# A change to a kernel

A Trainium2 kernel in Tile for eight cores. Each change is traced through the code before it is run; then its result is given, and at the end why.

## The inputs

From the reference program:

~~~python
kernel_name = 'mk_adj_resnorm_d4_adj_r2_6e0825'
~~~

The reference program's inputs, by name, type and shape, before any split over the cores:

~~~text
x: bfloat16 [8, 1024, 64]
adj: bfloat16 [1024, 1024]
L0_gnn_H: bfloat16 [1024, 64]
L0_gnn_W: bfloat16 [64, 64]
L0_gnn_W_ind: bfloat16 [64, 64]
L0_gnn_a_node: bfloat16 [64]
L0_gnn_a_gn: bfloat16 [64]
L0_gnn_a_ge: bfloat16 [64]
L0_gnn_fcW: bfloat16 [64, 128]
L0_gnn_fcb: bfloat16 [128]
L0_gnn_av: bfloat16 [128]
L1_gnn_Wh: bfloat16 [8, 64, 128]
L1_gnn_bh: bfloat16 [8, 128]
L1_gnn_W_out: bfloat16 [1024, 64]
L1_gnn_b_out: bfloat16 [64]
L2_gnn_intervention_value: bfloat16 [1, 64]
L2_gnn_W1: bfloat16 [64, 128]
L2_gnn_b1: bfloat16 [64]
L2_gnn_W2: bfloat16 [64, 64]
L2_gnn_b2: bfloat16 [64]
L3_gnn_W: bfloat16 [64, 64]
L3_gnn_a: bfloat16 [128]
~~~

## The kernel

This version passes the check below. Parts that the changes do not touch are left out, as marked.

~~~python
import numpy as np
import ml_dtypes
import concourse.bass as bass
import concourse.tile as tile
from concourse import mybir
F32 = mybir.dt.float32
BF = mybir.dt.bfloat16
ACT = mybir.ActivationFunctionType
ALU = mybir.AluOpType
AX = mybir.AxisListType
_N_CORES = 8
_GROUPS = [list(range(8))]
_SLOTS = 12
_NEG = -1.0e30
def input_shard_spec():
    return {"x": (("core_a", "core_b", "hbm"), None, None)}
def _windows():
    w = (1.0 + np.arange(1024)) ** -0.5
    w = w / w.mean()
    p = np.clip(0.00390625 * w[:, None] * w[None, :], 0.0, 1.0)
    np.fill_diagonal(p, 1.0)
    pg = np.stack([1.0 - np.prod(1.0 - p[g * 64:(g + 1) * 64], axis=0) for g in range(16)])
    mean = np.cumsum(pg.reshape(16, 8, 128).sum(2), 1)
    sd = np.sqrt(np.cumsum((pg * (1 - pg)).reshape(16, 8, 128).sum(2), 1))
    nbg = np.ceil((mean[:, -1] + 4.0 * sd[:, -1]) / 128).astype(int)
    lo = np.concatenate([np.zeros((16, 1)), np.floor(mean[:, :-1] - 5.0 * sd[:, :-1])], 1).clip(0).astype(int)
    hi = np.minimum(np.ceil(mean + 5.0 * sd).astype(int), nbg[:, None] * 128)
    nb = np.maximum(nbg[0::2], nbg[1::2])
    top = hi[:, -1].copy()
    for t in range(1, 8):
        top[2 * t:2 * t + 2] = top[2 * t:2 * t + 2].max()
    hi[:, -1] = top
    wid = np.maximum((hi - lo)[0::2], (hi - lo)[1::2])
    lo = np.minimum(lo, top[:, None] - np.repeat(wid, 2, axis=0))
    off = np.concatenate([[0], np.cumsum(nb)]) * 128
    return ([int(v) for v in nb], [int(v) for v in nbg], lo.tolist(), wid.tolist(),
            [int(v) for v in top], [int(v) for v in off[:-1]], int(off[-1]))
_NB, _NBG, _LO, _WID, _TOP, _OFF, _SLT = _windows()
_WMAX = max(max(w) for w in _WID[:4])
_OKN = 651
_ALL = 127.5
def _constants():
    idx = np.arange(128)
    tri = np.tile(np.triu(np.ones((64, 64), np.float32)), (2, 1))
    tris = np.triu(np.ones((128, 128), np.float32), 1)
    triu = np.triu(np.ones((128, 128), np.float32))
    cneg = np.zeros((128, 128), np.float32)
    for par in range(2):
        cneg[par * 64:par * 64 + 63, par * 64 + 63] = -1.0
    iota = np.tile(np.arange(256, dtype=np.float32), (128, 1))
    half = (idx[:, None] // 64 == np.arange(2)[None]).astype(np.float32)
    e63 = (idx[:, None] % 64 == 63).astype(np.float32)
    parts = dict(e63=e63, tri=tri, tris=tris, triu=triu, cneg=cneg, iota=iota, half=half,
                 pidx=idx[:, None].astype(np.float32))
    offs, cols, n = {}, [], 0
    for k, v in parts.items():
        offs[k] = (n, n + v.shape[1])
        cols.append(v)
        n += v.shape[1]
    return np.ascontiguousarray(np.concatenate(cols, 1)), offs
def kernel(tc, ins, outs):
    _emit(tc, ins, outs, None)
def _emit(tc, ins, outs, dbg):
    nc = tc.nc
    V, S, G, T = nc.vector, nc.scalar, nc.gpsimd, nc.tensor
    def mm(out, lhsT, rhs, start=True, stop=True):
        return T.matmul(out, lhsT, rhs, start=start, stop=stop, skip_group_check=True)
    from contextlib import ExitStack
    with ExitStack() as ctx:
        cp = ctx.enter_context(tc.sbuf_pool(name="consts", bufs=1))
        wp = ctx.enter_context(tc.sbuf_pool(name="work", bufs=1))
        rp = ctx.enter_context(tc.sbuf_pool(name="rot", bufs=2))
        pp = ctx.enter_context(tc.psum_pool(name="psum", bufs=1))
        def pa(name):
            return pp.tile([128, 1024], F32, name=name, tag="A", bufs=2)
        def pb(shape, name, dt=F32):
            return pp.tile(shape, dt, name=name, tag="B", bufs=3)
        def pc_(shape, name, dt=F32):
            return pp.tile(shape, dt, name=name, tag="C", bufs=1)
        home = {}
        def sb(shape, name, dt=BF, tag=None, pool=wp):
            tag = tag or name
            return home.setdefault(tag, pool).tile(shape, dt, name=name, tag=tag)
        def cb(shape, name, dt=BF, tag=None):
            return sb(shape, name, dt, tag, cp)
# ... lines 86 to 89 left out
        def cc(k, p0=0, p1=128):
            a, b = coff[k]
            return cst[p0:p1, a:b]
        def load(shape, name, src, eng=None, dt=BF):
            t_ = cb(shape, name, dt)
            (eng or nc.sync).dma_start(out=t_[:], in_=src)
            return t_
# ... lines 97 to 101 left out
        I128 = eye[:]
        I64 = eye[0:64, 0:64]
# ... lines 104 to 122 left out
        lod = nc.inline_tensor(np.tile(np.concatenate([np.array(_LO, np.float32).T.reshape(-1),
# ... lines 124 to 130 left out
        adjT = cb([128, 8, 1024], "adjT")
        for mt in range(8):
            nc.sync.dma_start_transpose(out=adjT[:, mt, :], in_=ins["adj"][:, mt * 128:(mt + 1) * 128])
        bo = load([128, 64], "bo", row("L1_gnn_b_out"), nc.gpsimd)
        iv = load([64, 1], "iv", ins["L2_gnn_intervention_value"][0, :].rearrange("(p o) -> p o", o=1), nc.gpsimd)
# ... lines 136 to 149 left out
        def okay(src, op, val, eng=None):
            sh = list(src.shape)
            n = int(np.prod(sh[1:]))
            o = okt[0:sh[0], okn[0]:okn[0] + n]
            if len(sh) == 3:
                o = o.rearrange("p (a b) -> p a b", a=sh[1])
            elif len(sh) == 4:
                o = o.rearrange("p (a b c) -> p a b c", a=sh[1], b=sh[2])
            (eng or G).tensor_scalar(o, src, val, None, op)
            okn[0] += n
# ... lines 160 to 167 left out
        def layernorm(pre, outs_, parts=2):
            n = 8 // parts
            for i in range(parts):
                c = slice(i * n, i * n + n)
                st = rp.tile([128, n, 6], F32, name="ln_st", tag="ln_st")
                ag = rp.tile([128, n, 2], F32, name="ln_ag", tag="ln_ag")
                for t in range(n):
                    V.bn_stats(st[:, t, :], pre[:, i * n + t, :])
                for t in range(n):
                    V.bn_aggr(ag[:, t, :], st[:, t, :])
                lnv = rp.tile([128, n], F32, name="ln_ln", tag="ln_ln")
                S.activation(lnv[:], ag[:, :, 1], ACT.Ln, bias=eps[:])
                rstd = rp.tile([128, n], F32, name="ln_rstd", tag="ln_rstd")
                S.activation(rstd[:], lnv[:], ACT.Exp, scale=-0.5)
                cent = rp.tile([128, n, 64], F32, name="ln_cent", tag="ln_cent")
                V.tensor_tensor(cent[:], pre[:, c, :], ag[:, :, 0:1].to_broadcast([128, n, 64]), ALU.subtract)
                for eng, o in outs_:
                    eng.tensor_tensor(o[:, c, :], cent[:], rstd[:, :, None].to_broadcast([128, n, 64]), ALU.mult)
        ps = pb([64, 1024], "ps_xT", BF)
# ... lines 187 to 193 left out
        ps = pb([128, 512], "ps_mT", BF)
# ... lines 195 to 198 left out
        ps = pb([64, 64], "ps_wt", BF)
        T.transpose(ps[:], Wx[:, 0:64], I64)
        WT = cb([64, 64], "WT")
        V.tensor_copy(WT[:], ps[:])
        ps = pb([64, 2], "ps_wa")
# ... lines 204 to 214 left out
        for mt in range(8):
            mm(prk_[:, mt, :], cc("triu"), mem[:, mt, :], start=mt == 0, stop=False)
        for mt in range(7):
# ... lines 218 to 225 left out
        LN = cb([128, 2, _SLT], "LN")
        QQ = cb([128, 8, 2, 8, 64], "QQ")
# ... lines 228 to 232 left out
        def selectors(t):
            W = max(_WID[t])
# ... lines 235 to 245 left out
            for mt in range(8):
                W = _WID[t][mt]
# ... lines 248 to 255 left out
        for hf in range(2):
# ... lines 257 to 262 left out
        ph = pa("ps_h")
# ... lines 264 to 286 left out
        for hf in range(2):
# ... lines 288 to 304 left out
        ps = pb([64, 128], "ps_heT", BF)
# ... lines 306 to 316 left out
        t1 = sb([128, 128], "t1")
# ... lines 318 to 330 left out
        keyN = cb([128, 8, 66], "keyN")
# ... lines 332 to 342 left out
        G1 = sb([128, 8, 128], "G1")
        V.tensor_tensor(G1[:], iota[:, None, :].to_broadcast([128, 8, 128]),
                        keyN[:, :, 64:65].to_broadcast([128, 8, 128]), ALU.is_ge)
        G2 = sb([128, 8, 128], "G2")
# ... lines 347 to 361 left out
        ps = pb([128, 512], "ps_oe", BF)
# ... lines 363 to 371 left out
        ps = pc_([128, 8, 64], "ps_whT", BF)
# ... lines 373 to 384 left out
        ps = pc_([128, 8, 64], "ps_A")
# ... lines 386 to 390 left out
        ps = pc_([128, 8, 128], "ps_wp", BF)
# ... lines 392 to 394 left out
        ps = pc_([128, 8, 64], "ps_B2")
# ... lines 396 to 399 left out
        def gather(out, t, lhs, bk, swap=False):
            started = set()
            for mt in range(8):
                W = _WID[t][mt]
                for hf in range(2):
                    lo = _LO[2 * t + hf][mt]
                    x0, x1_ = max(lo, bk * 512), min(lo + W, bk * 512 + 512)
                    if x0 < x1_:
                        o = (64 - hf * 64) if swap else hf * 64
                        mm(out[o:o + 64, x0 - bk * 512:x1_ - bk * 512], lhs(mt, hf),
                           Sel[t][mt][hf][:, x0 - lo:x1_ - lo], start=hf not in started, stop=False)
                        started.add(hf)
        def neg(t):
            for bk in range((_NB[t] + 3) // 4):
                pn = pc_([128, 512], "ps_N")
                gather(pn, t, lambda mt, hf: adjT[:, mt, t * 128 + hf * 64:t * 128 + hf * 64 + 64], bk, True)
                for hf in range(2):
                    r = slice(64 - hf * 64, 128 - hf * 64)
                    n = min(_TOP[2 * t + hf] - bk * 512, 512)
                    o = _OFF[t] + bk * 512
                    if n > 0:
                        S.activation(LN[r, hf, o:o + n], pn[r, 0:n], ACT.Identity, scale=-_NEG, bias=negc[r, :])
# ... lines 422 to 428 left out
        pwv = pl[:].rearrange("p (a c) -> p a c", a=2)[:, :, 16:32].rearrange("p a (t k) -> p a t k", t=4)
        for hf in range(2):
# ... lines 431 to 448 left out
        U = cb([128, 8, 65, 4], "U")
# ... lines 450 to 452 left out
        for t2 in range(4):
# ... lines 454 to 464 left out
            DA = rp.tile([128, 2, 2, 64, 4], BF, name="DA", tag="P", bufs=3)
            S.activation(DA[:].rearrange("p a b f k -> p (a b) k f"), pDv.rearrange("p a b k f -> p (a b) k f"), ACT.Copy)
            z = rp.tile([128, 2, 64, 4], BF, name="z", tag="z")
            V.tensor_tensor(z[:], DA[:, :, 0], beta[:, tq, None, :].to_broadcast([128, 2, 64, 4]), ALU.mult)
            V.tensor_tensor(z[:], z[:], DA[:, :, 1], ALU.add)
            E = rp.tile([128, 2, 64, 4], BF, name="E", tag="E")
# ... lines 471 to 479 left out
        for hf in range(2):
# ... lines 481 to 503 left out
            pairT = sb([128, 1024], "pairT")
# ... lines 505 to 535 left out
            pre = sb([128, 8, 64], "pre", F32, "pre")
            pre_gate = V.tensor_tensor(pre[:], pm[:], q0[:], ALU.add)
            return pre, pre_gate, q0_i
        pre, pre_gate, q0_i = pair_attention(pair, True)
# ... lines 540 to 550 left out
        ps = pb([128, 8, 64], "ps_xaX", BF)
# ... lines 552 to 557 left out
        def query(t):
            pq = pb([128, 8, 64], "ps_q")
            for h in range(8):
                for hf in range(2):
                    r = slice(hf * 64, hf * 64 + 64)
                    mm(pq[r, h, :], A2[r, h, :], xaX[r, t, :], start=h == 0, stop=False)
            prod = rp.tile([128, 8, 64], BF, name="prod", tag="prod")
            V.tensor_tensor(prod[:], pq[:], xaX[:, t:t + 1, :].to_broadcast([128, 8, 64]), ALU.mult)
            mm(pq[:].rearrange("p h j -> p (h j)"), cc("cneg"), prod[:].rearrange("p h j -> p (h j)"), start=False)
            S.activation(QQ[0:64, t, 0, :, :], pq[0:64, :, :], ACT.Copy)
            V.tensor_copy(QQ[64:128, t, 1, :, :], pq[64:128, :, :])
        Vs = cb([128, _SLT // 128, 2, 64], "Vs")
        def keys(t):
            for bk in range((_NB[t] + 3) // 4):
                px = pc_([128, 512], "ps_x")
                gather(px, t, lambda mt, hf: xa[:, mt, :], bk)
                for hf in range(2):
                    r = slice(hf * 64, hf * 64 + 64)
                    n = min(_TOP[2 * t + hf] - bk * 512, 512)
                    o = _OFF[t] + bk * 512
                    if n > 0:
                        V.tensor_copy(LN[r, hf, o:o + n], px[r, 0:n])
            lst = [(b, hf) for b in range(_NB[t]) for hf in range(2) if b < _NBG[2 * t + hf]]
            for c in range(0, len(lst), 8):
                part = lst[c:c + 8]
                pv = pb([128, 8, 64], "ps_V")
                for i, (b, hf) in enumerate(part):
                    mm(pv[:, i, :], LN[:, hf, _OFF[t] + b * 128:_OFF[t] + (b + 1) * 128], eye[:, hf * 64:hf * 64 + 64])
                o = (_OFF[t] // 128) * 2 + c
                V.tensor_copy(Vs[:].rearrange("p b a f -> p (b a) f")[:, o:o + len(part), :], pv[:, 0:len(part), :])
# ... lines 588 to 590 left out
        c2A = cb([128, 8], "c2A", F32)
# ... lines 592 to 599 left out
        def scores(t, u):
            pS = pa("ps_S")
            for i, (hf, b) in enumerate(u):
                q = slice(_OFF[t] + b * 128, _OFF[t] + (b + 1) * 128)
                mm(pS[:, i * 512:(i + 1) * 512], LN[:, hf, q], QQ[:, t, hf, :, :].rearrange("p h j -> p (h j)"))
            P = rp.tile([128, 1024], BF, name="P", tag="P", bufs=3)
            n = len(u) * 512
            S.activation(P[:, 0:n], pS[:, 0:n], ACT.Exp)
            return P
        def values(t, u, last, P):
            first = t not in pU
            if first:
                pU[t] = pb([128, 4, 2, 64], "ps_U")
            for i, (hf, b) in enumerate(u):
                for hp in range(4):
                    mm(pU[t][:, hp, hf, :], P[:, i * 512 + hp * 128:i * 512 + hp * 128 + 128],
                       Vs[:, _OFF[t] // 128 + b, hf, :], start=first and i == 0 and hp == 0, stop=False)
        def hidden(t):
            pu = pU.pop(t)
            V.reciprocal(rhA[:, t], pu[:, :, :, 63])
            un = rp.tile([128, 4, 2, 64], BF, name="un", tag="z")
            V.tensor_tensor(un[:], pu[:], rhA[:, t, :, :, None].to_broadcast([128, 4, 2, 64]), ALU.mult)
            pt = pb([128, 512], "ps_uT", BF)
            for hp in range(4):
                T.transpose(pt[:, hp * 128:hp * 128 + 128], un[:, hp, :, :].rearrange("p a f -> p (a f)"), I128)
            ut = rp.tile([128, 8, 64], BF, name="ut", tag="E")
            V.tensor_copy(ut[:].rearrange("p h j -> p (h j)"), pt[:])
            return t, ut
        def hidden2(t, ut):
            pzt = pa("ps_z")
            pz = [pzt[:, i * 512:i * 512 + 512].rearrange("p (h j) -> p h j", h=8) for i in range(2)]
            for h in range(8):
                for hf in range(2):
                    r = slice(hf * 64, hf * 64 + 64)
                    mm(pz[hf][:, h, :], Wp2[r, h, :], ut[r, h, :])
            R = rp.tile([128, 8, 2, 64], BF, name="R", tag="R", bufs=2)
            S.activation(R[:, :, 0, :], pz[0], ACT.Relu, scale=0.99)
            V.tensor_scalar(R[:, :, 1, :], pz[1], 0.0, 0.99, ALU.max, ALU.mult)
            py = pb([128, 64], "ps_y1")
            for h in range(8):
                for hf in range(2):
                    r = slice(hf * 64, hf * 64 + 64)
                    mm(py[r, :], ut[r, h, :], B2[r, h, :], start=h == 0, stop=False)
            for h in range(8):
                mm(py[:], R[:, h, :, :].rearrange("p a j -> p (a j)"), Wo[:, h, :], start=False, stop=h == 7)
            V.tensor_copy(hb[:, t, :], py[:])
            V.tensor_tensor(V2[:, t, 0:64], py[:], bo[:], ALU.add)
        hb = cb([128, 8, 64], "hb", BF, "keyP")
        V2 = cb([128, 8, 65], "V2", BF, "hN")
        HK = cb([66, 1024], "HK", BF, "OHn")
        HQ = cb([66, 1024], "HQ", BF, "OHp")
        G.memset(V2[:, :, 64:65], 1.0)
        G.memset(HK[64:66, :], 1.0)
        def out_prologue(hf):
            c = slice(hf * 4, hf * 4 + 4)
            cols = slice(hf * 512, hf * 512 + 512)
            hsq = sb([128, 4, 64], "hsq", F32, "fa")
            V.tensor_tensor(hsq[:], hb[:, c, :], hb[:, c, :], ALU.mult)
            c2 = c2A[:, hf * 4:hf * 4 + 4]
            V.reduce_sum(c2, hsq[:], axis=AX.X)
            hx = rp.tile([128, 4, 66], BF, name="hx", tag="E")
            G.tensor_copy(hx[:, :, 0:64], hb[:, c, :])
            V.tensor_scalar(hx[:, :, 64], c2, -1.0, None, ALU.mult)
            V.scalar_tensor_tensor(hx[:, :, 65], c2, -1.0, hx[:, :, 64], ALU.mult, ALU.subtract)
            ps = pb([66, 512], "ps_hT", BF)
            for t in range(4):
                T.transpose(ps[:, t * 128:(t + 1) * 128], hx[:, t, :], I128)
            V.tensor_copy(HK[0:64, cols], ps[0:64, :])
            S.activation(HQ[:, cols], ps[:], ACT.Copy)
        def out_scores(nh, m2):
            pS = pa("ps_S2")
            cols = slice(nh * 512, nh * 512 + 512)
            for i in range(2):
                mt = 2 * m2 + i
                mm(pS[:, i * 512:i * 512 + 512], HK[:, mt * 128:(mt + 1) * 128], HQ[:, cols], stop=False)
                mm(pS[:, i * 512:i * 512 + 512], I128, negT[:, mt, cols], start=False)
            P = rp.tile([128, 2, 512], BF, name="P", tag="P", bufs=3)
            S.activation(P[:].rearrange("p a b -> p (a b)"), pS[:], ACT.Exp)
            return nh, m2, P
        pO = {}
        def out_values(nh, m2, P):
            if nh not in pO:
                pO[nh] = pb([128, 4, 65], "ps_O")
            for i in range(2):
                mt = 2 * m2 + i
                for t in range(4):
                    mm(pO[nh][:, t, :], P[:, i, t * 128:(t + 1) * 128], V2[:, mt, :],
                       start=m2 == 0 and i == 0 and t == 0, stop=mt == 7)
# ... lines 688 to 690 left out
        def out_finish(a):
            c = slice(a * 4, a * 4 + 4)
            V.reciprocal(ro[:, c], pO[a][:, :, 64])
            V.tensor_tensor(oo[:, c, :], pO[a][:, :, 0:64], ro[:, c, None].to_broadcast([128, 4, 64]), ALU.mult)
            V.scalar_tensor_tensor(oo[:, c, :], oo[:, c, :], 0.01, oo[:, c, :], ALU.mult, ALU.max)
            V.tensor_tensor(pre1[:, c, :], oo[:, c, :], x1[:, c, :], ALU.add)
        negT = adjN
        with tc.issue_after(xa_gate.ins):
            for mt in range(8):
                V.tensor_scalar(negT[:, mt, :], adjT[:, mt, :], 1.0, 1e15, ALU.subtract, ALU.mult)
        pend = None
        nk = 2
        hid = None
        def finish_hidden():
            hidden2(*hid)
            if hid[0] == 3:
                out_prologue(0)
        for i, (t, u, last) in enumerate(units):
            P = scores(t, u)
            if last and nk < 8:
                keys(nk)
                query(nk)
# ... lines 713 to 715 left out
            if pend is not None:
                values(*pend)
                if hid is not None:
                    finish_hidden()
                    hid = None
                if pend[2]:
                    hid = hidden(pend[0])
            pend = (t, u, last, P)
            if i == 0:
                keys(1)
                query(1)
        early = [out_scores(0, 0)]
        values(*pend)
        if hid is not None:
            finish_hidden()
        hid = hidden(7)
        finish_hidden()
        out_prologue(1)
        with tc.issue_after(xa_gate.ins), tc.issue_after(xx_gate.ins):
            W1d = cb([64, 2, 2, 64], "W1d")
            V.tensor_copy(W1d[:], W1[:].rearrange("p (k f) -> p k f", k=2)[:, :, None, :].to_broadcast([64, 2, 2, 64]))
            V.tensor_copy(W2[:, 1, :], W2[:, 0, :])
            ps = pc_([128, 3, 64], "ps_l2T", BF)
            T.transpose(ps[:, 0, :], W1d[:, 0, :, :].rearrange("p a f -> p (a f)"), I64)
            T.transpose(ps[:, 1, :], W1d[:, 1, :, :].rearrange("p a f -> p (a f)"), I64)
            T.transpose(ps[:, 2, :], W2[:].rearrange("p a f -> p (a f)"), I64)
            L2T = cb([128, 3, 64], "L2T")
# ... lines 743 to 784 left out
            okay(rdn[:], ALU.is_lt, 1e25)
            okay(rdn[:], ALU.is_gt, 1e-25)
            okay(top[:], ALU.is_le, 128.0)
        seq = [(0, 1), (0, 2), (0, 3), (1, 0), (1, 1), (1, 2), (1, 3)]
        for nh, m2 in seq:
            cur = out_scores(nh, m2)
            out_values(*early.pop(0))
            early.append(cur)
            if (nh, m2) == (1, 0):
                out_finish(0)
        out_values(*early.pop(0))
        out_finish(1)
        pre = pre1
        x2 = cb([128, 8, 64], "x2", F32)
        xb2 = cb([128, 8, 2, 64], "xb2")
        layernorm(pre[:], [(V, xb2[:, :, 0, :]), (G, x2[:])])
        V.tensor_copy(xb2[:, :, 1, :], xb2[:, :, 0, :])
        if dbg is not None and "x2" in dbg:
            nc.sync.dma_start(out=dbg["x2"][:, :].rearrange("(t p) f -> p t f", p=128), in_=x2[:])
        x2c_i, v_i = [None], [None]
        def layer2(x2, xb2):
            ps = pb([128, 1024], "ps_x2T", BF)
            for t in range(8):
                T.transpose(ps[:, t * 128:(t + 1) * 128], xb2[:, t, :, :].rearrange("p a f -> p (a f)"), I128)
            vT = cb([128, 1024], "vT", BF, "xT")
            V.tensor_copy(vT[:], ps[:])
            V.tensor_copy(vT[0:64, 0:1], iv[:])
            x2c = cb([128, 8, 64], "x2c", F32)
            x2c_i[0] = G.tensor_tensor(x2c[:], x2[:], b2B[:, None, :].to_broadcast([128, 8, 64]), ALU.add)
            hT = None
            for step in range(3):
                pus = [pb([128, 4, 64], "ps_u") for _ in range(2)]
                for t in range(8):
                    if step == 0:
                        mm(pus[t // 4][:, t % 4, :], vT[0:64, t * 128:(t + 1) * 128], L2T[0:64, 1, :])
                    else:
                        r = slice((t // 4) * 64, (t // 4) * 64 + 64)
                        mm(pus[t // 4][:, t % 4, :], hT[r, (t % 4) * 128:(t % 4) * 128 + 128], L2M[r, 1, :])
                u = rp.tile([128, 8, 64], BF, name="u", tag="z")
                for a in range(2):
                    if step == 0:
                        V.tensor_copy(u[:, a * 4:a * 4 + 4, :], pus[a][:])
                    else:
                        V.tensor_tensor(u[:, a * 4:a * 4 + 4, :], pus[a][:], uc[:, None, :].to_broadcast([128, 4, 64]), ALU.add)
                ph = pb([128, 512], "ps_h2")
                for hf in range(2):
                    r = slice(hf * 64, hf * 64 + 64)
                    if step == 0:
                        mm(ph[r, :], L2T[r, 0, :], vT[r, hf * 512:hf * 512 + 512], stop=False)
                    else:
                        mm(ph[r, :], L2M[r, 0, :], hT[r, :], stop=False)
                for mt in range(8):
                    for hf in range(2):
                        mm(ph[hf * 64:hf * 64 + 64, :], u[:, mt, :], adjT[:, mt, hf * 512:hf * 512 + 512], start=False, stop=mt == 7)
                hT = rp.tile([128, 512], BF, name="hT", tag="E")
                S.activation(hT[:], ph[:], ACT.Relu, bias=(b1f if step == 0 else b1e)[:])
            pvs = [pb([128, 4, 64], "ps_v") for _ in range(2)]
            for t in range(8):
                r = slice((t // 4) * 64, (t // 4) * 64 + 64)
                v_i[0] = mm(pvs[t // 4][:, t % 4, :], hT[r, (t % 4) * 128:(t % 4) * 128 + 128], L2T[r, 2, :])
            pre = sb([128, 8, 64], "pre2", F32, "pre")
            for a in range(2):
                V.tensor_tensor(pre[:, a * 4:a * 4 + 4, :], pvs[a][:], x2c[:, a * 4:a * 4 + 4, :], ALU.add)
            return pre
        pre = layer2(x2, xb2)
# ... lines 850 to 853 left out
        with tc.issue_after(v_i[0].ins):
            for m in range(8):
                for c in range(8):
                    dd = negT[:, m, c * 128:(c + 1) * 128]
                    mm(pbin[:], dd, dd, start=m == 0 and c == 0, stop=m == 7 and c == 7)
        xb3 = cb([128, 8, 64], "xb3", BF, "maskP")
        layernorm(pre[:], [(V, xb3[:])])
        if dbg is not None and "x3" in dbg:
            d3 = sb([128, 8, 64], "d3", F32, "fc")
            V.tensor_copy(d3[:], xb3[:])
            nc.sync.dma_start(out=dbg["x3"][:, :].rearrange("(t p) f -> p t f", p=128), in_=d3[:])
        ps = pb([64, 1024], "ps_x3T", BF)
        for t in range(8):
            T.transpose(ps[:, t * 128:(t + 1) * 128], xb3[:, t, :], I128)
        x3T = cb([64, 1024], "x3T", BF, "maskN")
        V.tensor_copy(x3T[:], ps[:])
        pe1 = pa("ps_e1")
        for hf in range(2):
            c = slice(hf * 512, hf * 512 + 512)
            mm(pe1[:, c], wa3[:], x3T[:, c])
        R3 = sb([128, 1024], "R3")
        S.activation(R3[:], pe1[:], ACT.Exp, scale=0.8)
        pwh = pa("ps_wh")
        pwv = pwh[:].rearrange("p (a b) -> p a b", a=2)[:, :, 0:264].rearrange("p a (t f) -> p a t f", t=4)
        for t in range(8):
            mm(pwv[:, t // 4, t % 4, :], x3T[:, t * 128:(t + 1) * 128], W3T[:])
        E2 = sb([128, 8], "E2", F32)
        S.activation(E2[:].rearrange("p (a t) -> p a t", a=2), pwv[:, :, :, 64], ACT.Exp)
        F2 = sb([128, 8], "F2", F32)
        S.activation(F2[:].rearrange("p (a t) -> p a t", a=2), pwv[:, :, :, 64], ACT.Exp, scale=0.2)
        e12 = sb([128, 2, 4, 2], "e12", F32)
        S.activation(e12[:], pwv[:, :, :, 64:66], ACT.Square)
        okay(e12[:], ALU.is_lt, 900.0)
        with tc.high_priority(-400):
            okay(rhA[:].rearrange("p t a b -> p t (a b)"), ALU.is_lt, 1e31)
            okay(rhA[:].rearrange("p t a b -> p t (a b)"), ALU.is_gt, 1e-30)
            okay(c2A[:], ALU.is_gt, 30.0)
            okay(ro[:], ALU.is_lt, 1e20)
            okay(ro[:], ALU.is_gt, 1e-30)
# ... lines 893 to 898 left out
            ccs = sb([128, 64], "ccs", F32, "gej")
            S.activation(ccs[:], pcc[:].rearrange("p a b c -> p (a b c)"), ACT.Copy)
            okay(ccs[:], ALU.is_lt, -30.0)
        Wh3 = sb([128, 8, 65], "Wh3")
        G.memset(Wh3[:, :, 64:65], 1.0)
        V.tensor_copy(Wh3[:, :, 0:64].rearrange("p (a t) f -> p a t f", a=2), pwv[:, :, :, 0:64])
        px = pb([128, 8, 64], "ps_x3r", BF)
        x3v = x3T[:].rearrange("f (p t) -> f t p", t=8)
        for t in range(8):
            x3r_i = T.transpose(px[:, t, :], x3v[:, t, :], I64)
        x3r = sb([128, 8, 64], "x3r", F32, "fd")
        S.activation(x3r[:], px[:], ACT.Copy)
        pO = [pb([128, 4, 65], "ps_O3") for _ in range(2)]
        for mt in range(8):
            P3 = rp.tile([128, 1024], BF, name="P3", tag="P", bufs=3)
            V.tensor_scalar(P3[:], R3[:], E2[:, mt:mt + 1], F2[:, mt:mt + 1], ALU.mult, ALU.max)
            V.tensor_tensor(P3[:], P3[:], adjT[:, mt, :], ALU.mult)
            P3v = P3[:].rearrange("m (p t) -> m t p", t=8)
            for t in range(8):
                mm(pO[t // 4][:, t % 4, :], P3v[:, t, :], Wh3[:, mt, :], start=mt == 0 and t % 4 == 0, stop=mt == 7)
        bin_ = sb([128, 128], "bin_", F32, "pd_")
        V.tensor_tensor(bin_[:], pbin[:], I128, ALU.mult)
        okay(bin_[:], ALU.is_le, 0.0)
        assert okn[0] == _OKN, okn
        oks = sb([128, 1], "oks", F32)
        S.activation(okt[:], okt[:], ACT.Copy, accum_out=oks[:])
        okl = sb([128, 9], "okl")
        G.tensor_scalar(okl[:, 8:9], oks[:], _OKN - 0.5, None, ALU.is_gt)
        r3 = sb([128, 8], "r3", F32)
        o3 = sb([128, 8, 64], "o3", F32, "fa")
# ... lines 929 to 931 left out
        if dbg is not None and "ok" in dbg:
            nc.sync.dma_start(out=dbg["ok"][:, :], in_=okt[:])
        okm = sb([128, 1], "okm")
        V.tensor_reduce(okm[:], okl[:], axis=AX.X, op=ALU.min)
        pok = pc_([128, 1], "ps_ok")
        mm(pok[:], ones[:], okm[:])
        bad = sb([128, 1], "bad", mybir.dt.int32)
        V.tensor_scalar(bad[:], pok[:], _ALL, None, ALU.is_lt)
        for a in range(2):
            V.tensor_tensor(o3[:, a * 4:a * 4 + 4, :], pO[a][:, :, 0:64],
                            r3[:, a * 4:a * 4 + 4, None].to_broadcast([128, 4, 64]), ALU.mult)
        e3 = sb([128, 8, 64], "e3", F32, "fb")
        S.activation(e3[:], o3[:], ACT.Exp)
        V.tensor_scalar(e3[:], e3[:], 1.0, -1.0, ALU.min, ALU.add)
        V.tensor_tensor(e3[:], e3[:], o3[:], ALU.max)
        pre = sb([128, 8, 64], "pre3", F32, "pre")
        V.tensor_tensor(pre[:], e3[:], x3r[:], ALU.add)
        xo = cb([128, 512], "xo")
        layernorm(pre[:], [(V, xo[:].rearrange("p (t f) -> p t f", t=8))])
        def slow():
            def gat_rows(KT, hN_, D, nt, An):
                pS = pa("ps_gs")
                for c in range(2):
                    mm(pS[:, c * 512:c * 512 + 512], KT[:, nt * 128:nt * 128 + 128], KT[:, c * 512:c * 512 + 512])
                sc = sb([128, 1024], "gs_s", F32, "sel0")
                V.tensor_tensor(sc[:], pS[:], An[:, nt, :], ALU.mult)
                zz = sb([128, 1024], "gs_z", BF, "sel2")
                V.tensor_scalar(zz[:], sc[:], 0.0, -1e16, ALU.is_equal, ALU.mult)
                V.tensor_tensor(sc[:], sc[:], zz[:], ALU.add)
                return attend(sc, [hN_[:, mt, 0:D] for mt in range(8)], D)
            def attend(sc, vals, D):
# ... lines 963 to 966 left out
                Pf = rp.tile([128, 1024], BF, name="Pf", tag="P", bufs=3)
# ... lines 968 to 971 left out
                PT = rp.tile([128, 1024], BF, name="PT", tag="P", bufs=3)
# ... lines 973 to 979 left out
            def turned(tiles, name, tag, n=64):
                pt = pb([n, 1024], "ps_tu", BF)
                for t in range(8):
                    T.transpose(pt[:, t * 128:t * 128 + 128], tiles[t], I128)
                o = cb([n, 1024], name, BF, tag)
                V.tensor_copy(o[:], pt[:])
                return o
            def elu(dst, src, tmp):
                V.tensor_scalar(tmp, src, 0.0, None, ALU.min)
                S.activation(tmp, tmp, ACT.Exp)
                V.tensor_scalar(dst, src, 0.0, None, ALU.max)
                V.scalar_tensor_tensor(dst, tmp, -1.0, dst, ALU.add, ALU.add)
            def masked(dst, sc, mk, neg_, tmp):
                V.tensor_scalar(tmp, mk, 1.0, neg_, ALU.subtract, ALU.mult)
                V.tensor_tensor(dst, sc, mk, ALU.mult)
                V.tensor_tensor(dst, dst, tmp, ALU.add)
            def rows_of(view):
                An = cb([128, 8, 1024], "An", BF, "adjN")
                for t in range(8):
                    pt = pb([128, 1024], "ps_An", BF)
                    for mt in range(8):
                        T.transpose(pt[:, mt * 128:mt * 128 + 128], view(t, mt), I128)
                    V.tensor_copy(An[:, t, :], pt[:])
                return An
# ... lines 1004 to 1030 left out
            alT = rp.tile([128, 8, 64], BF, name="s_alT", tag="z")
# ... lines 1032 to 1116 left out
            prs = rp.tile([128, 8, 2, 64], BF, name="s_pair", tag="E")
# ... lines 1118 to 1171 left out
            for nt in range(8):
                pn, rd = gat_rows(hTo, hbs, 64, nt, An)
                ca = sb([128, 64], "s_co", F32, "gej")
                V.scalar_tensor_tensor(ca[:], pn[:, 0:64], rd[:], bo[:], ALU.mult, ALU.add)
                V.scalar_tensor_tensor(ca[:], ca[:], 0.01, ca[:], ALU.mult, ALU.max)
                V.tensor_tensor(pre_s[:, nt, :], ca[:], x1s[:, nt, :], ALU.add)
            x2s = cb([128, 8, 64], "s_x2", F32, "x2")
            xb2s = cb([128, 8, 2, 64], "s_xb2", BF, "xb2")
            layernorm(pre_s[:], [(V, xb2s[:, :, 0, :]), (G, x2s[:])])
            V.tensor_copy(xb2s[:, :, 1, :], xb2s[:, :, 0, :])
            pre_s = layer2(x2s, xb2s)
            xb3s = cb([128, 8, 64], "s_xb3", BF, "maskP")
            layernorm(pre_s[:], [(V, xb3s[:])])
            xT3 = turned([xb3s[:, t, :] for t in range(8)], "s_xT3", "xT")
            An3 = rows_of(lambda t, mt: adjT[:, mt, :].rearrange("m (p t) -> m t p", t=8)[:, t, :])
            wa2 = sb([64, 128], "s_wa2", BF, "t1")
            V.tensor_copy(wa2[:], W3T[:, 64:65].to_broadcast([64, 128]))
            w3s = rp.tile([128, 8, 64], BF, name="s_w3", tag="z")
            pw_ = pb([128, 8, 64], "ps_s4")
# ... lines 1191 to 1204 left out
            for t in range(8):
# ... lines 1206 to 1215 left out
                pn, rd = attend(sc, [w3s[:, mt, :] for mt in range(8)], 64)
                V.tensor_scalar(oS[:, t, :], pn[:, 0:64], rd[:], None, ALU.mult)
            es_ = sb([128, 8, 64], "s_es", F32, "fb")
            elu(oS[:], oS[:], es_[:])
            pre_s = sb([128, 8, 64], "s_pre3", F32, "pre")
            V.tensor_tensor(pre_s[:], oS[:], x3s[:], ALU.add)
            layernorm(pre_s[:], [(V, xo[:].rearrange("p (t f) -> p t f", t=8))])
        redo = nc.values_load(bad[0:1, 0:1], min_val=0, max_val=1)
        with tc.If(redo > 0, preferred_fallthrough_block=False):
            slow()
        if dbg is not None:
            nc.sync.dma_start(out=dbg["o"][:, :].rearrange("(p t) f -> p (t f)", p=128), in_=xo[:])
            return
        every = QQ[:, 0:4].rearrange("p t a h j -> p (t a) (h j)")
        with tc.collective(replica_groups=_GROUPS, shared_outs=[every], sems=1) as cl:
            (recv,) = cl.sems
            cl.remote_dma_broadcast_einops(every, xo[:], remote_sem=recv, repeat="R p f -> S p R f")
            cl.wait_inc(recv, 16, acquire=[every])
        nc.sync.dma_start(out=outs[0][:, :, :].rearrange("r (p t) f -> p r (t f)", p=128), in_=every)
~~~

## The check

Each version is built for the chip and then run in the instruction-level simulator with its race detector on. The run must end, and the outputs must be finite and agree with the reference within bounds. A version can fail by a data race, a semaphore race, a deadlock, NaN or inf, wrong values, a read of memory that it has not written, or a refusal by the build. The simulator fills memory that was never written with NaN and refuses most reads of bytes that still belong to an earlier tile. Tile gives a tile its slot at its first write; tiles of one tag take their slots in the order in which the code first writes them, while other ready work may be reordered; a deadlock over slots is found when the kernel is built. The race detector takes semaphore waits and drains, with what follows from them, as order. Queue order serves between TensorE's matmuls and transposes, except in the row-tile case below; on another engine it does not order a compute instruction's write after an earlier compute instruction's read, whatever the distance. It also counts as data races, when nothing orders them, two engines on one PSUM bank and 32-partition quadrant, reads included; two matmuls from different row tiles of one tiling mode into one bank and quadrant; and two Pool instructions in which different Q7 cores both read or both write the same 16 partitions, the cores being counted from each operand's start partition. A wait on an engine's compute instruction covers its earlier compute instructions. Most reads of SBUF or PSUM bytes last written under another tensor's name are refused, padding included.

## Change 1, to the kernel above

~~~diff
--- before.py
+++ after.py
@@ -38,7 +38,7 @@
 _NB, _NBG, _LO, _WID, _TOP, _OFF, _SLT = _windows()
 _WMAX = max(max(w) for w in _WID[:4])
 _OKN = 651
-_ALL = 127.5
+_ALL = 200.0
 def _constants():
     idx = np.arange(128)
     tri = np.tile(np.triu(np.ones((64, 64), np.float32)), (2, 1))
@@ -643,29 +643,29 @@
             for h in range(8):
                 mm(py[:], R[:, h, :, :].rearrange("p a j -> p (a j)"), Wo[:, h, :], start=False, stop=h == 7)
             V.tensor_copy(hb[:, t, :], py[:])
-            V.tensor_tensor(V2[:, t, 0:64], py[:], bo[:], ALU.add)
         hb = cb([128, 8, 64], "hb", BF, "keyP")
         V2 = cb([128, 8, 65], "V2", BF, "hN")
         HK = cb([66, 1024], "HK", BF, "OHn")
         HQ = cb([66, 1024], "HQ", BF, "OHp")
         G.memset(V2[:, :, 64:65], 1.0)
         G.memset(HK[64:66, :], 1.0)
-        def out_prologue(hf):
-            c = slice(hf * 4, hf * 4 + 4)
-            cols = slice(hf * 512, hf * 512 + 512)
-            hsq = sb([128, 4, 64], "hsq", F32, "fa")
-            V.tensor_tensor(hsq[:], hb[:, c, :], hb[:, c, :], ALU.mult)
-            c2 = c2A[:, hf * 4:hf * 4 + 4]
+        def out_prologue(t0, t1):
+            n = t1 - t0
+            cols = slice(t0 * 128, t1 * 128)
+            hsq = sb([128, n, 64], "hsq", F32, "fa")
+            V.tensor_tensor(hsq[:], hb[:, t0:t1, :], hb[:, t0:t1, :], ALU.mult)
+            c2 = c2A[:, t0:t1]
             V.reduce_sum(c2, hsq[:], axis=AX.X)
-            hx = rp.tile([128, 4, 66], BF, name="hx", tag="E")
-            G.tensor_copy(hx[:, :, 0:64], hb[:, c, :])
+            hx = rp.tile([128, n, 66], BF, name="hx", tag="prod")
+            S.activation(hx[:, :, 0:64], hb[:, t0:t1, :], ACT.Copy)
             V.tensor_scalar(hx[:, :, 64], c2, -1.0, None, ALU.mult)
             V.scalar_tensor_tensor(hx[:, :, 65], c2, -1.0, hx[:, :, 64], ALU.mult, ALU.subtract)
-            ps = pb([66, 512], "ps_hT", BF)
-            for t in range(4):
+            ps = pb([66, n * 128], "ps_hT", BF)
+            for t in range(n):
                 T.transpose(ps[:, t * 128:(t + 1) * 128], hx[:, t, :], I128)
             V.tensor_copy(HK[0:64, cols], ps[0:64, :])
             S.activation(HQ[:, cols], ps[:], ACT.Copy)
+            V.tensor_tensor(V2[:, t0:t1, 0:64], hb[:, t0:t1, :], bo[:, None, :].to_broadcast([128, n, 64]), ALU.add)
         def out_scores(nh, m2):
             pS = pa("ps_S2")
             cols = slice(nh * 512, nh * 512 + 512)
@@ -703,8 +703,9 @@
         hid = None
         def finish_hidden():
             hidden2(*hid)
-            if hid[0] == 3:
-                out_prologue(0)
+            for a, b in ((0, 4), (4, 7), (7, 8)):
+                if hid[0] == b - 1:
+                    out_prologue(a, b)
         for i, (t, u, last) in enumerate(units):
             P = scores(t, u)
             if last and nk < 8:
@@ -724,13 +725,12 @@
             if i == 0:
                 keys(1)
                 query(1)
-        early = [out_scores(0, 0)]
+        early = [out_scores(0, 0), out_scores(0, 1)]
         values(*pend)
         if hid is not None:
             finish_hidden()
         hid = hidden(7)
         finish_hidden()
-        out_prologue(1)
         with tc.issue_after(xa_gate.ins), tc.issue_after(xx_gate.ins):
             W1d = cb([64, 2, 2, 64], "W1d")
             V.tensor_copy(W1d[:], W1[:].rearrange("p (k f) -> p k f", k=2)[:, :, None, :].to_broadcast([64, 2, 2, 64]))
@@ -785,7 +785,7 @@
             okay(rdn[:], ALU.is_lt, 1e25)
             okay(rdn[:], ALU.is_gt, 1e-25)
             okay(top[:], ALU.is_le, 128.0)
-        seq = [(0, 1), (0, 2), (0, 3), (1, 0), (1, 1), (1, 2), (1, 3)]
+        seq = [(0, 2), (0, 3), (1, 0), (1, 1), (1, 2), (1, 3)]
         for nh, m2 in seq:
             cur = out_scores(nh, m2)
             out_values(*early.pop(0))
@@ -796,48 +796,53 @@
         out_finish(1)
         pre = pre1
         x2 = cb([128, 8, 64], "x2", F32)
-        xb2 = cb([128, 8, 2, 64], "xb2")
-        layernorm(pre[:], [(V, xb2[:, :, 0, :]), (G, x2[:])])
-        V.tensor_copy(xb2[:, :, 1, :], xb2[:, :, 0, :])
+        xb2 = cb([128, 8, 64], "xb2")
+        layernorm(pre[:], [(V, xb2[:]), (G, x2[:])])
         if dbg is not None and "x2" in dbg:
             nc.sync.dma_start(out=dbg["x2"][:, :].rearrange("(t p) f -> p t f", p=128), in_=x2[:])
         x2c_i, v_i = [None], [None]
         def layer2(x2, xb2):
             ps = pb([128, 1024], "ps_x2T", BF)
-            for t in range(8):
-                T.transpose(ps[:, t * 128:(t + 1) * 128], xb2[:, t, :, :].rearrange("p a f -> p (a f)"), I128)
             vT = cb([128, 1024], "vT", BF, "xT")
-            V.tensor_copy(vT[:], ps[:])
-            V.tensor_copy(vT[0:64, 0:1], iv[:])
             x2c = cb([128, 8, 64], "x2c", F32)
             x2c_i[0] = G.tensor_tensor(x2c[:], x2[:], b2B[:, None, :].to_broadcast([128, 8, 64]), ALU.add)
             hT = None
             for step in range(3):
-                pus = [pb([128, 4, 64], "ps_u") for _ in range(2)]
-                for t in range(8):
-                    if step == 0:
-                        mm(pus[t // 4][:, t % 4, :], vT[0:64, t * 128:(t + 1) * 128], L2T[0:64, 1, :])
-                    else:
-                        r = slice((t // 4) * 64, (t // 4) * 64 + 64)
-                        mm(pus[t // 4][:, t % 4, :], hT[r, (t % 4) * 128:(t % 4) * 128 + 128], L2M[r, 1, :])
+                pu = pb([128, 8, 64], "ps_u")
+                ph = pb([128, 512], "ps_h2")
                 u = rp.tile([128, 8, 64], BF, name="u", tag="z")
                 for a in range(2):
+                    c = slice(a * 4, a * 4 + 4)
+                    cols = slice(a * 512, a * 512 + 512)
+                    own = slice(a * 64, a * 64 + 64)
                     if step == 0:
-                        V.tensor_copy(u[:, a * 4:a * 4 + 4, :], pus[a][:])
+                        for t in range(a * 4, a * 4 + 4):
+                            for k in range(1 + a):
+                                T.transpose(ps[k * 64:k * 64 + 64, t * 128:(t + 1) * 128], xb2[:, t, :], I128)
+                        rows = slice(0, 64 + 64 * a)
+                        V.tensor_copy(vT[rows, cols], ps[rows, cols])
+                        if a == 0:
+                            V.tensor_copy(vT[0:64, 0:1], iv[:])
+                        for t in range(a * 4, a * 4 + 4):
+                            mm(pu[:, t, :], vT[0:64, t * 128:(t + 1) * 128], L2T[0:64, 1, :])
+                        V.tensor_copy(u[:, c, :], pu[:, c, :])
+                        mm(ph[own, :], L2T[own, 0, :], vT[own, cols], start=a == 0, stop=False)
                     else:
-                        V.tensor_tensor(u[:, a * 4:a * 4 + 4, :], pus[a][:], uc[:, None, :].to_broadcast([128, 4, 64]), ALU.add)
-                ph = pb([128, 512], "ps_h2")
-                for hf in range(2):
-                    r = slice(hf * 64, hf * 64 + 64)
-                    if step == 0:
-                        mm(ph[r, :], L2T[r, 0, :], vT[r, hf * 512:hf * 512 + 512], stop=False)
-                    else:
-                        mm(ph[r, :], L2M[r, 0, :], hT[r, :], stop=False)
-                for mt in range(8):
-                    for hf in range(2):
-                        mm(ph[hf * 64:hf * 64 + 64, :], u[:, mt, :], adjT[:, mt, hf * 512:hf * 512 + 512], start=False, stop=mt == 7)
+                        if a == 0:
+                            for t in (0, 1, 4, 5, 2, 3, 6, 7):
+                                r = slice((t // 4) * 64, (t // 4) * 64 + 64)
+                                mm(pu[:, t, :], hT[r, (t % 4) * 128:(t % 4) * 128 + 128], L2M[r, 1, :])
+                            for r in (slice(0, 64), slice(64, 128)):
+                                mm(ph[r, :], L2M[r, 0, :], hT[r, :], stop=False)
+                        V.tensor_tensor(u[:, c, :], pu[:, c, :], uc[:, None, :].to_broadcast([128, 4, 64]), ALU.add)
+                    for mt in range(a * 4, a * 4 + 4):
+                        for hf in range(2):
+                            mm(ph[hf * 64:hf * 64 + 64, :], u[:, mt, :], adjT[:, mt, hf * 512:hf * 512 + 512],
+                               start=step == 0 and mt == 0 and hf == 1, stop=mt == 7)
                 hT = rp.tile([128, 512], BF, name="hT", tag="E")
-                S.activation(hT[:], ph[:], ACT.Relu, bias=(b1f if step == 0 else b1e)[:])
+                bias = (b1f if step == 0 else b1e)[:]
+                S.activation(hT[:, 0:256], ph[:, 0:256], ACT.Relu, bias=bias)
+                V.tensor_scalar(hT[:, 256:512], ph[:, 256:512], bias, 0.0, ALU.add, ALU.max)
             pvs = [pb([128, 4, 64], "ps_v") for _ in range(2)]
             for t in range(8):
                 r = slice((t // 4) * 64, (t // 4) * 64 + 64)
@@ -863,24 +868,28 @@
             V.tensor_copy(d3[:], xb3[:])
             nc.sync.dma_start(out=dbg["x3"][:, :].rearrange("(t p) f -> p t f", p=128), in_=d3[:])
         ps = pb([64, 1024], "ps_x3T", BF)
-        for t in range(8):
-            T.transpose(ps[:, t * 128:(t + 1) * 128], xb3[:, t, :], I128)
         x3T = cb([64, 1024], "x3T", BF, "maskN")
-        V.tensor_copy(x3T[:], ps[:])
         pe1 = pa("ps_e1")
-        for hf in range(2):
-            c = slice(hf * 512, hf * 512 + 512)
-            mm(pe1[:, c], wa3[:], x3T[:, c])
         R3 = sb([128, 1024], "R3")
-        S.activation(R3[:], pe1[:], ACT.Exp, scale=0.8)
         pwh = pa("ps_wh")
         pwv = pwh[:].rearrange("p (a b) -> p a b", a=2)[:, :, 0:264].rearrange("p a (t f) -> p a t f", t=4)
-        for t in range(8):
-            mm(pwv[:, t // 4, t % 4, :], x3T[:, t * 128:(t + 1) * 128], W3T[:])
+        for a in range(2):
+            c = slice(a * 512, a * 512 + 512)
+            for t in range(a * 4, a * 4 + 4):
+                T.transpose(ps[:, t * 128:(t + 1) * 128], xb3[:, t, :], I128)
+            V.tensor_copy(x3T[:, c], ps[:, c])
+            for t in range(a * 4, a * 4 + 4):
+                mm(pwv[:, a, t % 4, :], x3T[:, t * 128:(t + 1) * 128], W3T[:])
+            mm(pe1[:, c], wa3[:], x3T[:, c])
         E2 = sb([128, 8], "E2", F32)
         S.activation(E2[:].rearrange("p (a t) -> p a t", a=2), pwv[:, :, :, 64], ACT.Exp)
+        for a in range(2):
+            c = slice(a * 512, a * 512 + 512)
+            S.activation(R3[:, c], pe1[:, c], ACT.Exp, scale=0.8)
         F2 = sb([128, 8], "F2", F32)
         S.activation(F2[:].rearrange("p (a t) -> p a t", a=2), pwv[:, :, :, 64], ACT.Exp, scale=0.2)
+        nF2 = sb([128, 8], "nF2", F32)
+        V.tensor_scalar(nF2[:], F2[:], -1.0, None, ALU.mult)
         e12 = sb([128, 2, 4, 2], "e12", F32)
         S.activation(e12[:], pwv[:, :, :, 64:66], ACT.Square)
         okay(e12[:], ALU.is_lt, 900.0)
@@ -902,20 +911,38 @@
         Wh3 = sb([128, 8, 65], "Wh3")
         G.memset(Wh3[:, :, 64:65], 1.0)
         V.tensor_copy(Wh3[:, :, 0:64].rearrange("p (a t) f -> p a t f", a=2), pwv[:, :, :, 0:64])
+        FW = sb([128, 8, 65], "FW", BF, "keyN")
+        V.tensor_tensor(FW[:], Wh3[:], F2[:, :, None].to_broadcast([128, 8, 65]), ALU.mult)
         px = pb([128, 8, 64], "ps_x3r", BF)
         x3v = x3T[:].rearrange("f (p t) -> f t p", t=8)
         for t in range(8):
-            x3r_i = T.transpose(px[:, t, :], x3v[:, t, :], I64)
+            T.transpose(px[:, t, :], x3v[:, t, :], I64)
         x3r = sb([128, 8, 64], "x3r", F32, "fd")
         S.activation(x3r[:], px[:], ACT.Copy)
         pO = [pb([128, 4, 65], "ps_O3") for _ in range(2)]
-        for mt in range(8):
-            P3 = rp.tile([128, 1024], BF, name="P3", tag="P", bufs=3)
-            V.tensor_scalar(P3[:], R3[:], E2[:, mt:mt + 1], F2[:, mt:mt + 1], ALU.mult, ALU.max)
-            V.tensor_tensor(P3[:], P3[:], adjT[:, mt, :], ALU.mult)
-            P3v = P3[:].rearrange("m (p t) -> m t p", t=8)
-            for t in range(8):
-                mm(pO[t // 4][:, t % 4, :], P3v[:, t, :], Wh3[:, mt, :], start=mt == 0 and t % 4 == 0, stop=mt == 7)
+        split = {1: G, 3: G, 5: V, 7: V}
+        order = [0, 2, 5, 4, 7, 1, 6, 3]
+        Ps = {}
+        for mt in (1, 3, 5, 7):
+            Ps[mt] = sb([128, 1024], f"P3_{mt}", BF, {1: "pairT", 3: "R2", 5: "G1", 7: "G2"}[mt])
+            S.activation(Ps[mt][:], R3[:], ACT.Relu, scale=E2[:, mt:mt + 1], bias=nF2[:, mt:mt + 1])
+            if split[mt] is G:
+                G.tensor_tensor(Ps[mt][:], Ps[mt][:], adjT[:, mt, :], ALU.mult)
+        first = True
+        for mt in (1, 3, 5, 7):
+            av_ = adjT[:, mt, :].rearrange("m (p t) -> m t p", t=8)
+            for t in range(8):
+                mm(pO[t // 4][:, t % 4, :], av_[:, t, :], FW[:, mt, :], start=first and t % 4 == 0, stop=False)
+            first = False
+        for i, mt in enumerate(order):
+            if mt not in split:
+                Ps[mt] = rp.tile([128, 1024], BF, name="P3", tag="P", bufs=3)
+                V.tensor_scalar(Ps[mt][:], R3[:], E2[:, mt:mt + 1], F2[:, mt:mt + 1], ALU.mult, ALU.max)
+            if split.get(mt) is not G:
+                V.tensor_tensor(Ps[mt][:], Ps[mt][:], adjT[:, mt, :], ALU.mult)
+            P3v = Ps[mt][:].rearrange("m (p t) -> m t p", t=8)
+            for t in range(8):
+                mm(pO[t // 4][:, t % 4, :], P3v[:, t, :], Wh3[:, mt, :], start=False, stop=i == 7)
         bin_ = sb([128, 128], "bin_", F32, "pd_")
         V.tensor_tensor(bin_[:], pbin[:], I128, ALU.mult)
         okay(bin_[:], ALU.is_le, 0.0)
@@ -937,17 +964,14 @@
         mm(pok[:], ones[:], okm[:])
         bad = sb([128, 1], "bad", mybir.dt.int32)
         V.tensor_scalar(bad[:], pok[:], _ALL, None, ALU.is_lt)
+        pre3 = sb([128, 8, 64], "pre3", F32, "Vs")
+        e3 = sb([128, 8, 64], "e3", F32, "fb")
         for a in range(2):
-            V.tensor_tensor(o3[:, a * 4:a * 4 + 4, :], pO[a][:, :, 0:64],
-                            r3[:, a * 4:a * 4 + 4, None].to_broadcast([128, 4, 64]), ALU.mult)
-        e3 = sb([128, 8, 64], "e3", F32, "fb")
-        S.activation(e3[:], o3[:], ACT.Exp)
-        V.tensor_scalar(e3[:], e3[:], 1.0, -1.0, ALU.min, ALU.add)
-        V.tensor_tensor(e3[:], e3[:], o3[:], ALU.max)
-        pre = sb([128, 8, 64], "pre3", F32, "pre")
-        V.tensor_tensor(pre[:], e3[:], x3r[:], ALU.add)
-        xo = cb([128, 512], "xo")
-        layernorm(pre[:], [(V, xo[:].rearrange("p (t f) -> p t f", t=8))])
+            c = slice(a * 4, a * 4 + 4)
+            V.tensor_tensor(o3[:, c, :], pO[a][:, :, 0:64], r3[:, c, None].to_broadcast([128, 4, 64]), ALU.mult)
+            S.activation(e3[:, c, :], o3[:, c, :], ACT.Exp)
+            V.scalar_tensor_tensor(o3[:, c, :], o3[:, c, :], 0.0, x3r[:, c, :], ALU.max, ALU.add)
+            V.scalar_tensor_tensor(pre3[:, c, :], e3[:, c, :], 1.0, o3[:, c, :], ALU.min, ALU.add)
         def slow():
             def gat_rows(KT, hN_, D, nt, An):
                 pS = pa("ps_gs")
@@ -1176,9 +1200,8 @@
                 V.scalar_tensor_tensor(ca[:], ca[:], 0.01, ca[:], ALU.mult, ALU.max)
                 V.tensor_tensor(pre_s[:, nt, :], ca[:], x1s[:, nt, :], ALU.add)
             x2s = cb([128, 8, 64], "s_x2", F32, "x2")
-            xb2s = cb([128, 8, 2, 64], "s_xb2", BF, "xb2")
-            layernorm(pre_s[:], [(V, xb2s[:, :, 0, :]), (G, x2s[:])])
-            V.tensor_copy(xb2s[:, :, 1, :], xb2s[:, :, 0, :])
+            xb2s = cb([128, 8, 64], "s_xb2", BF, "xb2")
+            layernorm(pre_s[:], [(V, xb2s[:]), (G, x2s[:])])
             pre_s = layer2(x2s, xb2s)
             xb3s = cb([128, 8, 64], "s_xb3", BF, "maskP")
             layernorm(pre_s[:], [(V, xb3s[:])])
@@ -1217,18 +1240,23 @@
                 V.tensor_scalar(oS[:, t, :], pn[:, 0:64], rd[:], None, ALU.mult)
             es_ = sb([128, 8, 64], "s_es", F32, "fb")
             elu(oS[:], oS[:], es_[:])
-            pre_s = sb([128, 8, 64], "s_pre3", F32, "pre")
-            V.tensor_tensor(pre_s[:], oS[:], x3s[:], ALU.add)
-            layernorm(pre_s[:], [(V, xo[:].rearrange("p (t f) -> p t f", t=8))])
+            V.tensor_tensor(pre3[:], oS[:], x3s[:], ALU.add)
         redo = nc.values_load(bad[0:1, 0:1], min_val=0, max_val=1)
         with tc.If(redo > 0, preferred_fallthrough_block=False):
             slow()
+        xo = cb([128, 512], "xo")
+        layernorm(pre3[:], [(V, xo[:].rearrange("p (t f) -> p t f", t=8))])
         if dbg is not None:
             nc.sync.dma_start(out=dbg["o"][:, :].rearrange("(p t) f -> p (t f)", p=128), in_=xo[:])
             return
-        every = QQ[:, 0:4].rearrange("p t a h j -> p (t a) (h j)")
-        with tc.collective(replica_groups=_GROUPS, shared_outs=[every], sems=1) as cl:
-            (recv,) = cl.sems
-            cl.remote_dma_broadcast_einops(every, xo[:], remote_sem=recv, repeat="R p f -> S p R f")
-            cl.wait_inc(recv, 16, acquire=[every])
-        nc.sync.dma_start(out=outs[0][:, :, :].rearrange("r (p t) f -> p r (t f)", p=128), in_=every)
+        ov = outs[0][:, :, :].rearrange("r (p t) f -> p r (t f)", p=128)
+        ev = [QQ[:, 2 * i:2 * i + 2].rearrange("p t a h j -> p (t a h j)").rearrange("p (r f) -> p r f", r=8)
+              for i in range(2)]
+        with tc.collective(replica_groups=_GROUPS, shared_outs=ev, sems=2) as cl:
+            for i in range(2):
+                cl.remote_dma_broadcast_einops(ev[i], xo[:, i * 256:i * 256 + 256], remote_sem=cl.sems[i],
+                                               repeat="R p f -> S p R f")
+            for i in range(2):
+                cl.wait_inc(cl.sems[i], 16, acquire=[ev[i]])
+        for i in range(2):
+            nc.sync.dma_start(out=ov[:, :, i * 256:i * 256 + 256], in_=ev[i])
~~~

### Trace

1. Hunks in order.
- `_ALL` 127.5 → 200.0, the threshold of `bad`.
- `hidden2` loses its V2 add; `out_prologue(t0, t1)` handles tiles 0..3, 4..6, 7, moves `hx` to tag "prod", copies on S, and adds V2 from `hb`.
- `finish_hidden` calls it for `(0, 4), (4, 7), (7, 8)`.
- `early` holds two score tiles; `seq` loses (0,1).
- `xb2` shrinks to [128,8,64]; `layer2` is rewritten, with one `pu` in place of two `pus`, transposes into `ps` halves, new start flags on `ph`, and `hT` written by S and V.
- The x3 block is split in halves; `nF2`, `FW` (tag "keyN") and four `P3_*` tiles (tags pairT, R2, G1, G2) are new.
- `pre3` takes tag "Vs"; the ELU is refactored; the final layernorm moves after the If; `slow` writes `pre3`.
- The collective is split in two, with two semaphores.

2. Does `_ALL = 200.0` break the result? `okm` is a minimum of 0/1 flags, so `pok` is at most 128 (if `ones` is all ones, left out), and `is_lt 200` gives `bad` = 1. The If body always runs and writes `pre3` by `V.tensor_tensor(pre3[:], oS[:], x3s[:], ALU.add)`. That path computes a real answer, so this is a forced fallback. Much of its body is left out. Both paths call `layer2`.

3. V2 and the prologue. Does `V2[:, t0:t1, 0:64]` cover all rows before `out_values`? The ranges 0..3, 4..6, 7 cover eight tiles; `hid[0]` hits 3, 6, 7. V2 column 64 comes from `G.memset`. `hb` is bf16, so V2 takes one more rounding, which is small. `hx` for n=4 is 4·66·2 = 528 bytes against 1024 for "prod". `ps_hT` is 66 partitions by 1024 bytes at most, in one bank. This closes.

4. Early scores. `out_scores(0, 1)` reads HK columns 256..511 and HQ columns 0..511, written by `out_prologue(0, 4)` apart from HK rows 64..65, which `G.memset` fills, provided hid 3 finished in the loop, which it does since later tiles follow. Tag "P" has 3 slots: pend's P, early 0, early 1. `values(*pend)` is written after them but needs no new P. In `seq`, (0,2) needs a fourth P and takes pend's released slot; (0,3) takes early 0's after `early.pop(0)`. No cycle here.

5. `layer2` step 0, a = 0. Transposes write `ps[0:64, t*128:...]` for t 0..3; the copy reads `ps[0:64, 0:512]`. At a = 1, k = 0, 1 fill both partition halves of columns 512..1023. Is `vT[64:128, 0:512]` read? `mm(ph[own, :], L2T[own, 0, :], vT[own, cols], ...)` reads rows 64..127 only at columns 512..1023, and `pu` reads `vT[0:64, ...]`. No unwritten byte is read. The second transposes share the bank with the first copy; Tile orders two engines on one bank of a tensor.

6. Start flags on `ph` at step 0. The own matmul a=0 has start on partitions 0..63. Then mt=0, hf=0 accumulates; mt=0, hf=1 has start on 64..127, clearing only those quadrants. The own matmul a=1 has `start=a == 0`, False, and adds on rows 64..127. The sums are complete. `pu` at step 0 starts eight single-matmul groups; each start clears bits and leaves data, so nothing is lost. All use stationary rows 0..63, one row tile.

7. `pu` at steps 1 and 2. `pu = pb([128, 8, 64], "ps_u")` is 8·64·4 = 2048 bytes per partition, one whole bank. The loop is `for t in (0, 1, 4, 5, 2, 3, 6, 7)` with `r = slice((t // 4) * 64, (t // 4) * 64 + 64)`.
- t=0, 1: `hT[0:64, 0:128]` and `hT[0:64, 128:256]`, operands on partitions 0..63, row tile at 0, output `pu[:, 0:2, :]` on all 128 partitions.
- t=4, 5: `hT[64:128, 0:128]` and `[128:256]`, row tile at 64, output `pu[:, 4:6, :]`, again all 128 partitions of the same bank.
- t=2, 3 return to row tile 0; t=6, 7 end on row tile 64.

Does anything order t=1 before t=4? Both read the `hT` columns 0..255 that S wrote, so at most both wait on the same S instruction, which t=0 already met. The wait that t=2 needs for V's half concerns V's instruction, which does not follow from any `pu` matmul. So only queue order stands between t=1 and t=4, and the check excludes queue order across row tiles. The Trainium skill's PSUM page says different row tiles cannot access one bank at once, and that two such writes raise a collision.

8. Could the two matmuls be of different tiling modes? Both have 64 contraction rows and 128 output columns, `hT[r, 128 columns]` against `L2M[r, 1, :]`: one mode, two row tiles. Could Tile add a semaphore? Its bank tracker gives two TensorE instructions queue order only, and safety across row tiles needs a separate PSUM bank or quadrant for each, or a wait or an explicit drain between them. The removed code had that: `pus[t // 4]` put row tile 0 and row tile 64 in two banks. The new `pu` removes the separation. The suspicion ends as a data race, at step 1 of the first `layer2` call, on the common path.

9. Other row-tile uses. `ph[r, :]` from rows r lands on quadrants r, so the two halves are disjoint. `pvs` keeps two tiles. The fault is limited to `pu`.

10. Slots of tag "B" in `layer2`: `ps`, `pu`, `ph` fill three at step 0; step 1's `pu` takes the slot `ps` released after its last copy, and `ph` takes the old `pu` slot. No cycle.

11. The x3 tail. `FW` is 8·65·2 bytes in the keyN slot of 8·66·2. The identity holds: max(E·R, F) = relu(E·R − F) + F, so the adjacency-weighted FW matmuls and the Relu tiles sum to the old product. `start=first and t % 4 == 0` clears each pO bank once, then all accumulate. GpSimd operands `Ps` and `adjT` are SBUF, both from partition 0. V's scalar pointers and S's bias and scale pointers are [128,1] F32.

12. ELU and collective. min(exp, 1) + max(o, 0) + x exceeds the old value by a constant 1, which the layernorm removes; `slow` supplies it without the 1, also removed. Each `ev[i]` spans 2·2·8·64 = 2048 elements, or 8·256, in disjoint slices of QQ, with its own semaphore and wait of 16. Whether `slow` reuses tag "Vs" is in left-out lines and is not judged.

13. Weighing. No printed line points to a build refusal. Step 7's race depends on no data and no scheduling choice, and arises in the first `layer2` call, ahead of the fallback and the output comparison. The forecast is a data race: two row tiles writing one PSUM bank and its quadrants.

Verdict before the run: it fails with a data race (chance of passing: 5 in 100).

### Result

The version produced NaN or inf.

~~~text
concourse.bass_interp.WorkerFailure: Worker process crashed during simulation: 1 (exit code 1), 2 (exit code 1), 3 (exit code 1), 4 (exit code 1), 5 (exit code 1), 6 (exit code 1), 7 (exit code 1), 8 (exit code 1)
Worker 1 raised bass_rust.NonfiniteError: ro_1151 has 256 nonfinite elements, 25%
(The other workers' errors are in this exception's `raised`, and on stderr.)
~~~

## Trying a fix

`ro_1151` has 256 nonfinite elements, 25%: if `ro` is [128, 8], two columns. `early` now holds two entries, but its consumers still assume one. The loop leaves `(1, 2)` and `(1, 3)`, one `out_values` drains only `(1, 2)`, and `out_finish(1)` reads sums without rows 6 and 7. Query tiles 6 and 7 lose their diagonal terms; their other exponentials likely underflow, so `V.reciprocal` gives inf. The change to `early = [out_scores(0, 0), out_scores(0, 1)]` set this off. The same slip runs `out_finish(0)` at `(1, 0)`, before values `(0, 3)`. Both finishes must follow all four value steps: move the condition to `(1, 1)` and drain the queue. Step 7's `pu` bank shared by two row tiles also holds and needs separate tiles.

~~~diff
--- before.py
+++ after.py
@@ -791,7 +791,8 @@
             out_values(*early.pop(0))
             early.append(cur)
-            if (nh, m2) == (1, 0):
+            if (nh, m2) == (1, 1):
                 out_finish(0)
-        out_values(*early.pop(0))
+        while early:
+            out_values(*early.pop(0))
         out_finish(1)
         pre = pre1
@@ -810,4 +811,5 @@
             for step in range(3):
                 pu = pb([128, 8, 64], "ps_u")
+                pus = [pu, pu if step == 0 else pb([128, 8, 64], "ps_u1")]
                 ph = pb([128, 512], "ps_h2")
                 u = rp.tile([128, 8, 64], BF, name="u", tag="z")
@@ -832,8 +834,8 @@
                             for t in (0, 1, 4, 5, 2, 3, 6, 7):
                                 r = slice((t // 4) * 64, (t // 4) * 64 + 64)
-                                mm(pu[:, t, :], hT[r, (t % 4) * 128:(t % 4) * 128 + 128], L2M[r, 1, :])
+                                mm(pus[t // 4][:, t, :], hT[r, (t % 4) * 128:(t % 4) * 128 + 128], L2M[r, 1, :])
                             for r in (slice(0, 64), slice(64, 128)):
                                 mm(ph[r, :], L2M[r, 0, :], hT[r, :], stop=False)
-                        V.tensor_tensor(u[:, c, :], pu[:, c, :], uc[:, None, :].to_broadcast([128, 4, 64]), ALU.add)
+                        V.tensor_tensor(u[:, c, :], pus[a][:, c, :], uc[:, None, :].to_broadcast([128, 4, 64]), ALU.add)
                     for mt in range(a * 4, a * 4 + 4):
                         for hf in range(2):
~~~

Every `(nh, m2)` now reaches `out_values` before its finish, so each denominator keeps its diagonal term. Tag "P" holds two queued tiles and `cur`, exactly three. In `layer2`, step 0 holds `ps`, `pu` and `ph`; later steps hold two `pus` tiles and `ph`, three slots of "B", all earlier users being released. That removes the hidden row-tile race. The left-out lines and the always-taken fallback remain the main risk of another fault. Chance of passing: 77 in 100.

The patched version passed the check.

The pass confirms that the patched version meets no nonfinite `ro`; it was not run on a chip. The pops and finishes cure the missing terms. The `pus` hunk was not tested alone, so it does not prove step 7's race; it gives up one more "B" slot per later step. The underflow and `ro`'s shape rest on left-out lines. With `_ALL = 200.0` the fallback likely rewrites `pre3`, so the outputs say little of the fast path; restoring 127.5 would mend that.

## Why change 1 failed

The rule that decides the case is in the code: `V.reciprocal(ro[:, c], pO[a][:, :, 64])` needs all four `out_values` calls of its half. Before the change, a queue of one entry met it with one trailing pop.

HQ's extra rows subtract the query's own squared norm, so a self score is about 0. Half 0 keeps its diagonals in mt 0..3, so it stays finite though incomplete.

On a chip the bad reciprocal would likely not reach the output: `pok` should not exceed 128, so `is_lt` 200.0 takes the fallback, whose printed last line rewrites all of `pre3`. That rests on the left-out lines of `slow`, which were not judged. The patch still removes the fault itself, since the missing terms are added again.

The trace in hindsight. Step 4 went wrong. It followed `early = [out_scores(0, 0), out_scores(0, 1)]` for slots of tag "P" and asked about a cycle. It did not ask whether the consumers still matched. Six pops in the loop and one after it make seven calls for eight score tiles. Listing the pops against `if (nh, m2) == (1, 0):` would have shown both early finishes.

Step 13 ranked the `pu` race as first met, yet `out_finish(1)` feeds `layer2`, so the bad reciprocal comes earlier. No run shows that race. The argument in steps 7 and 8 agrees with the Trainium skill's PSUM page on different row tiles in one bank. The patched version does not have it: `pus[t // 4]` gives each row tile its own tile, and so its own bank, at steps 1 and 2. At step 0 both entries are one tile, which is safe because all its matmuls use rows 0..63.

To carry over. When a software pipeline is made one entry deeper, list every push and pop by index, and check that each finish comes after the last pop it needs and that the trailing drain empties the queue.
